# A change to a kernel

A Trainium2 kernel in raw Bass. Each change is traced through the code before it is run; then its result is given, and at the end why.

## The inputs

From the reference program:

~~~python
kernel_name = 'mk_gps_d1_gnn_r16_3d0857'
~~~

The reference program's inputs, by name, type and shape:

~~~text
x: float32 [3125, 256]
src: int32 [100000]
dst: int32 [100000]
edge_attr_3: float32 [100000, 3]
L0_gnn_W1: float32 [256, 259]
L0_gnn_b1: float32 [256]
L0_gnn_W2: float32 [256, 512]
L0_mix_Wq: float32 [4, 256, 256]
L0_mix_Wk: float32 [4, 256, 256]
L0_mix_Wv: float32 [4, 256, 256]
L0_mix_Wo: float32 [4, 256, 256]
L0_mix_bo: float32 [4, 256]
L0_mix_ln1_g: float32 [4, 256]
L0_mix_ln1_b: float32 [4, 256]
L0_mix_W1: float32 [4, 256, 1024]
L0_mix_b1: float32 [4, 1024]
L0_mix_W2: float32 [4, 1024, 256]
L0_mix_b2: float32 [4, 256]
L0_mix_ln2_g: float32 [4, 256]
L0_mix_ln2_b: float32 [4, 256]
L0_ffn_gate_w: float32 [256, 16]
L0_ffn_gate_b: float32 [16]
L0_ffn_w1: float32 [16, 256, 512]
L0_ffn_b1: float32 [16, 512]
L0_ffn_w2: float32 [16, 512, 256]
L0_ffn_b2: float32 [16, 256]
L0_ffn_gamma: float32 [256]
L0_ffn_beta: float32 [256]
~~~

## The kernel

This version passes the check below. Parts that the changes do not touch are left out, as marked.

~~~python
import concourse.bass as bass
from concourse import mybir
from contextlib import ExitStack
INPUTS = ['x', 'src', 'dst', 'edge_attr_3', 'L0_gnn_W1', 'L0_gnn_b1', 'L0_gnn_W2',
          'L0_mix_Wq', 'L0_mix_Wk', 'L0_mix_Wv', 'L0_mix_Wo', 'L0_mix_bo', 'L0_mix_ln1_g', 'L0_mix_ln1_b',
          'L0_mix_W1', 'L0_mix_b1', 'L0_mix_W2', 'L0_mix_b2', 'L0_mix_ln2_g', 'L0_mix_ln2_b',
          'L0_ffn_gate_w', 'L0_ffn_gate_b', 'L0_ffn_w1', 'L0_ffn_b1', 'L0_ffn_w2', 'L0_ffn_b2',
          'L0_ffn_gamma', 'L0_ffn_beta']
def build(nc, x, src, dst, edge_attr, gnn_W1, gnn_b1, gnn_W2,
          Wq, Wk, Wv, Wo, bo, ln1_g, ln1_b, W1, b1, W2, b2, ln2_g, ln2_b,
          gate_w, gate_b, ew1, eb1, ew2, eb2, gamma, beta, out):
    f32, f32r, bf16, i32 = mybir.dt.float32, mybir.dt.float32r, mybir.dt.bfloat16, mybir.dt.int32
    ALU, ACT, AX = mybir.AluOpType, mybir.ActivationFunctionType, mybir.AxisListType
    ds = bass.ds
    N, D = x.shape
    T = 125
    NT = N // T
    GT = 5
    NG = NT // GT
    KD = D // 128
    L = Wq.shape[0]
    H, DH = 8, D // 8
    FF = W1.shape[2]
    NF = FF // 128
# ... lines 25 to 32 left out
    NS = E // SE
    EP = 100
    EC = NS // EP
    NPAIR = NS + NT - 1
    PG = 2
    NEG = NPAIR // PG
    PQ = NPAIR // EC
    AC = EC * ST
    ROUNDS = -(-NS * NT // NPAIR)
    EA = 3
    NE, F = ew1.shape[0], ew1.shape[2]
    NFE = F // 128
    SL = 128
    SPLIT = ((0, 112), (112, T))
    MT = (2 * N + NE * (SL - 1)) // SL
# ... lines 48 to 57 left out
    with ExitStack() as ctx:
        def sb(name, shape, dt=f32):
            return ctx.enter_context(nc.sbuf_tensor(name, shape, dt))
# ... lines 61 to 65 left out
        def sem(name):
            return ctx.enter_context(nc.semaphore(name))
        X = sb("X", [T, NT * D])
        agg = sb("agg", [T, NT * D])
        ident = sb("ident", [128, 128])
# ... lines 71 to 89 left out
        inv_tile = over("inv_tile", [T, 2, NT, 2 * MT], bf16)
        PAD = PC[0][1] * T
        TTW = GT * T + 1
        TT = sb("TT", [128, KD, TTW])
        xT_all = over("xT", [128, 2, KD, 128], f32)
        xT_room = sb("xT_room", [128, 2 * KD * 128])
        QT = sb("QT", [128, KD, GT * T])
        V5 = sb("V5", [T, GT, KD, 129])
# ... lines 98 to 104 stand in the diff
        mvA = sb("mvA", [T, NT, 2])
        stdA = sb("stdA", [T, NT])
# ... lines 107 to 148 left out
        rounds_i = sb("rounds_i", [1, 1], i32)
        bank = [pb(f"bank{i}", [128, 512]) for i in range(8)]
        edge_bank, sum_bank = (bank[1], bank[2]), bank[3]
        RING = [bank[4], bank[6], bank[7]]
        ROW = [bank[5], bank[0]]
        SC = hid[:, :, :].rearrange("p f n -> p (f n)")
# ... lines 155 to 193 left out
        tok_p = sb("tok_p", [T, 1])
        tok_t = sb("tok_t", [T, NT])
# ... lines 196 to 205 left out
        iota_e = sb("iota_e", [T, NE])
# ... lines 207 to 213 left out
        NTE, GTE = NT * NE, GT * NE
        sel12 = router[:, 0:2 * NTE]
# ... lines 216 to 229 stand in the diff
        XB = 4
        W1e = [W1_s[:, :, F * i:F * i + F] for i in range(2)] + [
# ... lines 232 to 238 stand in the diff
        hT = [QT[:, i, 0:NFE * SL].rearrange("p (c n) -> p c n", n=SL) for i in range(2)]
        yo = [sb("yo0", [128, D])[:, :], eT[:, 1, D:2 * D]]
# ... lines 241 to 247 left out
        chosen = agg[:, 0:NT * MT].bitcast(bf16).rearrange("p (k t m) -> p k t m", k=2, m=MT)
# ... lines 249 to 252 left out
        consts, cdep, wparts_done, ws_done, wT_T, wT_cp = (sem(n) for n in ("consts", "cdep", "wparts_done", "ws_done", "wT_T", "wT_cp"))
# ... lines 254 to 273 left out
        b_stat, b_aggr, b_std, b_rstd = (sem(n) for n in ("b_stat", "b_aggr", "b_std", "b_rstd"))
        l_init, k_max, m_new, nb_done, cd_done, m_cp, corr_done = (sem(n) for n in (
            "l_init", "k_max", "m_new", "nb_done", "cd_done", "m_cp", "corr_done"))
        cn_done, rk_done = sem("cn_done"), sem("rk_done")
        q_max, q_exp, q_sum, q_rec, q_norm = (sem(n) for n in ("q_max", "q_exp", "q_sum", "q_rec", "q_norm"))
        edges_done, x_added, zn_made = sem("edges_done"), sem("x_added"), sem("zn_made")
        c_ss, c_nrm, c_rn, c_y, c_stat, c_aggr, c_std, c_rstd = (sem(n) for n in (
# ... lines 281 to 286 stand in the diff
        y_out, row_made, w_made, w_slots, y_sum = (sem(n) for n in ("y_out", "row_made", "w_made", "w_slots", "y_sum"))
        sum_out = [sem(f"sum_out{i}") for i in range(2)]
        rows_back = [sem(f"rows_back{g}") for g in range(NG)]
        f_n, out_done = sem("f_n"), sem("out_done")
# ... lines 291 to 296 left out
        LNU = 2 * KD
        RING_GA = 4 + LNU + GT
        RP = ((0, 2), (2, 3), (3, 5))
        NRP = len(RP)
# ... lines 301 to 308 left out
        RING_E, ROW_E = RING_C + 3 * NRP * NG, ROW_C + (NRP + 1) * NG
        ring_x = [RING_C + 2 * NRP * g + NRP * max(g - 2, 0) for g in range(NG)]
        ring_agg = [u + NRP for u in ring_x]
        ring_z = [ring_agg[g + 2] + NRP if g + 2 < NG else RING_E - NRP * (NG - g) for g in range(NG)]
        row_out = [ROW_C + NRP * g + max(g - 1, 0) for g in range(NG)]
        row_gate = [row_out[g + 2] - 1 if g + 2 < NG else ROW_E - (NG - g) for g in range(NG)]
# ... lines 315 to 324 stand in the diff
            return ring_k(l, NG) + RING_MP + sum(RING_GP[:g])
        def row_k(l, g):
            return ROW_A + l * ROW_L + g * ROW_GA
# ... lines 328 to 334 stand in the diff
            return 3 + NG + sum(1 + (n + 2 < NG) for n in range(g))
# ... lines 336 to 364 left out
        def pe_edges(ge, group, s, first=False):
# ... lines 366 to 392 left out
        def dve_edges(e, ge, group, s, first=False, last=False):
# ... lines 394 to 425 left out
        def sp_attr(ge, e, s, first=False):
# ... lines 427 to 467 left out
        def pool_tables_a(r):
# ... lines 469 to 477 left out
        def pe_tables(r):
# ... lines 479 to 487 left out
        def act_tables(r):
            nc.scalar.wait_ge(t_T, r * 3 + 1)
            nc.scalar.activation(blk_row[0:1, :], bank[6][0:1, 0:NPAIR], ACT.Copy).then_inc(t_cp, 1)
            for n, (b, to) in enumerate(((1, src_T), (3, dst_T))):
                nc.scalar.wait_ge(t_T, r * 3 + 2 + n)
                for c in range(EC):
                    nc.scalar.activation(to[:, ST * PQ * c:ST * PQ * (c + 1)].rearrange("p (q i) -> p i q", i=ST),
                                         bank[b + c][0:ET, 0:ST * PQ].rearrange("p (i q) -> p i q", i=ST), ACT.Copy).then_inc(t_cp, 1)
        def sp_tables(r):
            by_tile = attr_d.rearrange("(c q) i r e -> c i q (r e)", q=PQ)
            for c in range(AC):
                nc.sync.wait_ge(a_split, r * (4 * AC) + 4 * c + 4)
                for i in range(3):
                    nc.sync.dma_start(by_tile[c // ST, c % ST][:, 9 * i * ET:9 * (i + 1) * ET],
# ... lines 502 to 510 stand in the diff
                    first(r)
                    if middle is not None:
                        with eng.Fori(1, NEG - 1) as e:
                            middle(e, r * NEG + e)
                    last(r)
        block = ctx.enter_context(nc.Block())
        @block.sync
        def _(sp):
# ... lines 519 to 552 left out
            def load(dst_ap, src_ap, s):
                sp.dma_start(dst_ap, src_ap).then_inc(s, 16)
            def attr_group(group, e):
                for s in range(PG):
                    sp_attr(group * PG + s, e * PG + s, s)
# ... lines 558 to 583 left out
            for a, b in SPLIT:
                sp.dma_start(y_d[1][0:N, :].rearrange("(t p) d -> p t d", p=T)[a:b],
                             zeros[a:b, :].unsqueeze(1).to_broadcast([b - a, NT, D])).then_inc(y_out, 16)
# ... lines 587 to 592 stand in the diff
            attr_steps(EG_FIRST * PG + PG, EG_FIRST * PG + PG + ST_A)
            for l in range(L):
                attr_steps(step_k(l, 0) + (PG if l == 0 else 0), step_k(l, NG) + 1)
# ... lines 596 to 598 left out
                else:
                    sp.wait_ge(cn_done, L + 1)
# ... lines 601 to 603 left out
                attr_steps(step_k(l, NG) + 1, step_k(l + 1, 0))
                if l + 1 < L:
                    sp.wait_ge(row_full, row_k(l + 1, 0))
# ... lines 607 to 616 stand in the diff
            sp.wait_ge(ring_full, ring_x[0] + NRP)
            load_rows(XN_B[2], xn_d, 2, rows_back[2])
            sp.wait_ge(edges_done, 1)
            load_rows(X_B[3], x, 3, x_in[3])
            for i in range(2):
                sp.dma_start(y_d[i][N:N + SL, :], gam_s[:, :]).then_inc(y_out, 16)
            sp.wait_ge(ring_full, ring_x[1] + NRP)
# ... lines 624 to 629 stand in the diff
                    sp.dma_start(zn_d[g * GT * T:(g + 1) * GT * T, :].rearrange("(t p) d -> p t d", p=T)[a:b],
                                 agg[a:b, g * GT * D:(g + 1) * GT * D].rearrange("p (t d) -> p t d", d=D)).then_inc(zn_out, 16)
                for a, b in SPLIT:
                    sp.dma_start(y_d[0][g * GT * T:(g + 1) * GT * T, :].rearrange("(t p) d -> p t d", p=T)[a:b],
# ... lines 634 to 655 stand in the diff
                for i in range(2):
# ... lines 657 to 664 left out
        def _(pool):
# ... lines 666 to 682 left out
            pool.affine_select(out=hm, in_=hm, compare_op=ALU.is_ge, fill=0.0, base=DH - 1,
                               pattern=[[DH, 128 // DH], [0, DH]], channel_multiplier=-1).then_inc(consts, 1)
            pool.iota(iota_n[:, :], [[1, T]], base=0, channel_multiplier=0, allow_small_or_imprecise_dtypes=True).then_inc(consts, 1)
            pool.iota(iota_s[:, :], [[1, SL]], base=0, channel_multiplier=0, allow_small_or_imprecise_dtypes=True).then_inc(consts, 1)
            pool.iota(spare_row[:, :], [[0, 1]], base=N, channel_multiplier=1, allow_small_or_imprecise_dtypes=True).then_inc(consts, 1)
            pool.iota(tok_p[:, :], [[0, 1]], base=-T, channel_multiplier=1, allow_small_or_imprecise_dtypes=True).then_inc(consts, 1)
            pool.iota(tok_t[:, :], [[1, NT]], base=1, channel_multiplier=0, allow_small_or_imprecise_dtypes=True).then_inc(consts, 1)
# ... lines 690 to 696 stand in the diff
            pool.memset(arest[:, 3:5, :], 0.0).then_inc(zmade, 1)
            pool.memset(agg[:, :], 0.0).then_inc(consts, 1)
# ... lines 699 to 715 left out
            def gathers(e):
                for j in range(PG * ST):
                    if j % 2 == 0:
                        pool.wait_ge(z_done, e * (2 * PG) + j // 2 + 1)
# ... lines 720 to 738 stand in the diff
                if m >= XB:
                    pool.wait_ge(ring_full, RING_E + 1 + max(2 * (m - XB) - 1, 0))
                pool.indirect_dma_start(xs[m % XB], None, zn_d[:, :],
                                        bass.IndirectOffsetOnAxis(ap=slot_tok[:, m:m + 1], axis=0)).then_inc(xs_in[m % XB], 16)
# ... lines 743 to 752 left out
            for m in range(MT):
                if m + XB < MT:
                    slot_rows(m + XB)
                if m % 8 == 4 and m // 8 < NG:
                    part = tile(X, m // 8 * GT, GT).rearrange("p (t d) -> p t d", d=D)
                    pool.tensor_tensor(part, part, bet_s[0:T, :].unsqueeze(1).to_broadcast([T, GT, D]), ALU.add).then_inc(xb_done, 1)
                add_rows(m)
        @block.scalar
# ... lines 761 to 768 stand in the diff
                act.wait_ge(wT_T, 2 + i)
                act.activation(W2T[:, 2 * i:2 * i + 2, :].rearrange("p k d -> p (k d)"), bank[7 if i == 0 else 5][:, :], ACT.Copy).then_inc(wT_cp, 1)
            def std(to, var, s):
                act.activation(to, var, ACT.Sqrt, bias=epsc[0:T, :]).then_inc(s, 1)
            def features(u, loc, gain, shift):
                for pc, (a, b) in enumerate(PC):
                    for k in range(KD):
                        i = KD * pc + k
                        act.wait_ge(ring_full, u + i + 1)
                        act.activation(TT[:, k, TT_PIECES[pc]], RING[(loc + i) % 3][:, 0:(b - a) * T], ACT.Identity,
                                       bias=shift(k), scale=gain(k)).then_inc(ring_act, 1)
# ... lines 780 to 786 stand in the diff
                for j in range(GT):
                    act.wait_ge(hn_done, g * GT + j + 1)
                    act.activation(tile(X, g * GT + j), hn[:, j, :], ACT.Copy).then_inc(xcopied, 1)
                    copy_tile(g * GT + j, j, TT[:, :, j * T:(j + 1) * T], T)
            act.wait_ge(ws_done, 49)
            act.activation(Wst[:, :], bank[5][:, :].bitcast(bf16), ACT.Copy).then_inc(wT_cp, 1)
            act_tables(0)
            act.wait_ge(par_in, (4 * L + L) * 16)
            def edges(group, s):
                act_edges(group * PG + s, s)
            def both(group):
                for s in range(PG):
# ... lines 799 to 804 stand in the diff
                def ln_col(l, w, k):
# ... lines 806 to 829 left out
                for g in range(NG):
                    u0, q0 = ring_k(l, g), l * (2 * NG) + g * 2
                    for pc, (a, b) in enumerate(PC):
                        act.wait_ge(cd_done, q0 + pc + 1)
                        act.activation(corr[:, pc, :], cdiff[:, pc, :], ACT.Exp).then_inc(corr_done, 1)
# ... lines 835 to 841 stand in the diff
                    for j in range(GT):
# ... lines 843 to 859 left out
                for g in range(NG):
                    u0, e0 = ring_p(l, g), step_p(l, g)
                    for f in range(NF):
                        for pc, (a, b) in enumerate(PC):
                            u = u0 + 2 * f + pc
                            act.wait_ge(ring_full, u + 1)
                            act.activation(hid[:, f, a * T:b * T], RING[(u - RING_A) % 3][:, 0:(b - a) * T], ACT.Gelu,
                                           bias=b1_s[:, l * NF + f:l * NF + f + 1]).then_inc(ring_act, 1)
# ... lines 868 to 890 left out
            def pairs_T(u, to):
                for i, (a, b) in enumerate(RP):
                    act.wait_ge(ring_full, u + i + 1)
# ... lines 894 to 902 stand in the diff
                    for j in range(a, b):
                        act.activation(sqj[:, j, :], HLB[g % 2][:, j, :], ACT.Square, accum_out=ss[:, j:j + 1]).then_inc(c_ss, 1)
                act.wait_ge(c_ss, g * GT + GT)
                act.activation(nrm[:, :], ss[:, :], ACT.Sqrt).then_inc(c_nrm, 1)
            pairs_T(ring_agg[0], TT)
# ... lines 908 to 936 stand in the diff
                for t in range(XB):
                    expert_tile(i * XB + (1 + t), (1 + t) % XB)
            for m in range(MT - XB + 1, MT):
# ... lines 940 to 943 left out
        @block.tensor
# ... lines 945 to 951 stand in the diff
                    ins = pe.transpose(bank[6][:, 256 * k + 128 * h:256 * k + 128 * h + 128], gW1[:, h, 128 * k:128 * k + 128], ident[:, :])
# ... lines 953 to 971 left out
            def tile_T(u, loc, rows, parts=T):
                to = slot(u, loc)
# ... lines 974 to 976 left out
            def row(u, loc, products, cols=D, parts=T):
                to = row_slot(u, loc)
# ... lines 979 to 981 left out
            def rows(u, loc, i, products):
                a, b = RP[i]
                to = row_slot(u + i, loc + i)
# ... lines 985 to 1006 left out
            def edges(group, s, first=False):
                pe_edges(group * PG + s, group, s, first=first)
            def both(group, first=False):
                for s in range(PG):
                    edges(group, s, first=first and s == 0)
# ... lines 1012 to 1017 stand in the diff
                pe.wait_ge(ring_act, u - 1)
                return RING[(u - RING_A) % 3]
# ... lines 1020 to 1022 left out
            def rows_at(u, i, products, inner=None):
                a, b = RP[i]
                to = row_of(u + i)
# ... lines 1026 to 1032 left out
            def normalised_T(n, u):
                for pc, (a, b) in enumerate(PC):
                    for k in range(KD):
                        to = ring(u + KD * pc + k)
# ... lines 1037 to 1042 left out
            for l in range(L):
# ... lines 1044 to 1047 left out
                def queries_T(g):
                    pe.wait_ge(q_norm, l * NG + g + 1)
                    for j in range(GT):
                        to = ring(ring_qT(l, g) + j)
# ... lines 1052 to 1065 left out
                for g in range(NG):
                    u0, r0 = ring_k(l, g), row_k(l, g)
                    pe.wait_ge(ring_act, u0 + 1)
                    for pc, (a, b) in enumerate(PC):
                        for h in range(KD):
                            to = ring(u0 + 2 * pc + h)
                            for k in range(KD):
                                ins = pe.matmul(to[:, 0:(b - a) * T], Wk_s[:, k, 128 * h:128 * h + 128], TT[:, k, TT_PIECES[pc]],
                                                start=k == 0, stop=k == KD - 1)
# ... lines 1075 to 1081 stand in the diff
                    for pc, (a, b) in enumerate(PC):
                        for j in range(a, b):
                            pe.wait_ge(ring_act, u0 + (2 * pc + 3))
                            to = ring(u0 + LNU + 4 + j)
# ... lines 1086 to 1089 left out
                    for pc, (a, b) in enumerate(PC):
                        to = row_of(r0 + NRP + pc)
# ... lines 1092 to 1104 left out
                to = ring(uM)
# ... lines 1106 to 1121 left out
                for g in range(NG):
                    u0, e0, r2 = ring_p(l, g), step_p(l, g), row_f2(l, g)
                    for f in range(NF):
                        part = slice(128 * f, 128 * f + 128)
                        for pc, (a, b) in enumerate(PC):
                            if f == 0:
                                pe.wait_ge(ring_act, ring_h2(l, g) + (KD * pc + KD + 1))
                            to = ring(u0 + 2 * f + pc)
# ... lines 1130 to 1158 left out
            def pairs_T(u, rows):
                for i, (a, b) in enumerate(RP):
                    to = ring(u + i)
                    for k in range(KD):
                        for j in range(a, b):
                            at = (k * (b - a) + j - a) * T
                            ins = pe.transpose(to[:, at:at + T], rows(j)[:, 128 * k:128 * k + 128], ident[0:T, 0:T])
                    ins.then_inc(ring_full, 1)
            def graph_T(g):
# ... lines 1168 to 1175 stand in the diff
                pe.wait_ge(t_cp, r * 5 + 5)
                pe.sem_inc(settle_pe, 1)
                both(r * NEG, first=True)
# ... lines 1179 to 1185 stand in the diff
                pairs_T(ring_agg[g], lambda j: tile(agg, g * GT + j))
            def graph_rows(g):
                for i in range(NRP):
                    pe.wait_ge(ring_act, ring_agg[g] + i + 2)
                    rows_at(row_out[g], i, lambda j: [(QT[:, k, j * T:(j + 1) * T], W2T[:, k, :]) for k in range(KD)]
                            + [(TT[:, k, j * T:(j + 1) * T], W2T[:, KD + k, :]) for k in range(KD)])
            def gate(g):
                pe.wait_ge(zn_made, g * GT + GT)
                pairs_T(ring_z[g], lambda j: tile(agg, g * GT + j))
                to = row_of(row_gate[g])
                for j in range(GT):
                    pe.wait_ge(ring_act, ring_z[g] + pair_of(j) + 2)
                    for k in range(KD):
                        ins = pe.matmul(to[0:T, j * NE:(j + 1) * NE], eT[:, k, j * T:(j + 1) * T], gw_s[:, k, :], start=k == 0, stop=k == KD - 1)
                ins.then_inc(row_full, 1)
            def ranks(g):
                pe.wait_ge(r_mask, g + 1)
                part = slice(g * GTE, (g + 1) * GTE)
                pe.matmul(bank[1][0:T, part], tri[:, :], mask[:, part], start=True, stop=False)
                pe.matmul(bank[1][0:T, part], ones[0:T, 0:T], counted[:, part], start=False, stop=True)
            for g in range(NG):
                if g:
                    graph_T(g)
                sums_T(g)
                if g >= 2:
# ... lines 1211 to 1223 stand in the diff
                    ins = pe.matmul(RING[2][:, 0:2 * MT], inv_row[:, k, t, :], inv_tile[:, k, t, :], start=k == 0 and t == 0,
                                    stop=k == 1 and t == NT - 1)
                ins.then_inc(inv_done, 1)
            def slots_T(mi, s):
                pe.wait_ge(xs_in[s], mi * 16 + 16)
                for k in range(KD):
# ... lines 1230 to 1236 stand in the diff
                                        start=k == 0, stop=k == KD - 1)
                ins.then_inc(ring_full, 1)
            def down(m, mi, s):
                pe.wait_ge(w2_in[s], mi * 32 + 32)
# ... lines 1241 to 1244 left out
            def expert_tile(m, mi, s, first=False, last=False):
                u = m * 2 + (RING_E + 1)
                pe.wait_ge(ring_act, u + 1 if first else u)
                if not last:
                    slots_T(mi + (s + 1) // XB, (s + 1) % XB)
                up(mi, s)
                if not first:
                    pe.wait_ge(ring_act, u + 1)
                    down(m - 1, mi - (s == 0), (s - 1) % XB)
# ... lines 1254 to 1271 left out
        def _(dve):
# ... lines 1273 to 1278 left out
            chain = [0]
            def link(ins):
# ... lines 1281 to 1287 stand in the diff
            link(dve.tensor_reduce(hl[:, EC:2 * EC], dt, AX.X, ALU.min))
            link(dve.tensor_tensor(above, hl[:, :].unsqueeze(2).to_broadcast([EP, 2 * EC, NT - 1]),
                                   thr[:, :].unsqueeze(1).to_broadcast([EP, 2 * EC, NT - 1]), ALU.is_ge))
# ... lines 1291 to 1362 left out
            def edges(e, group, s, first=False, last=False):
                dve_edges(e * PG + s, group * PG + s, group, s, first=first, last=last)
            def both(e, group, first=False, last=False):
                for s in range(PG):
                    edges(e, group, s, first=first and s == 0, last=last and s == PG - 1)
# ... lines 1368 to 1371 left out
            for e in range(EG_FIRST):
                both(e, e, first=e == 0)
# ... lines 1374 to 1381 stand in the diff
                dve.wait_ge(a_std, n)
# ... lines 1383 to 1385 left out
            for l in range(L):
# ... lines 1387 to 1442 left out
                for g in range(NG):
# ... lines 1444 to 1446 left out
                    for pc, (a, b) in enumerate(PC):
# ... lines 1448 to 1458 left out
                        dve.scalar_tensor_tensor(cdiff[:, pc, :], mO[:, :], SCALE, nb[:, pc, :], ALU.mult, ALU.add).then_inc(cd_done, 1)
                        dve.wait_ge(cd_done, q0 + pc + 1)
                        dve.tensor_copy(mO[:, :], mN[:, :]).then_inc(m_cp, 1)
                        for i in ((0, 1), (2,))[pc]:
                            c, d = RP[i]
# ... lines 1464 to 1470 stand in the diff
                    if g == 0 and l > 0:
                        inverse_std(NG - 2, NG, l * A_STD + 1)
                    step(eg + 1)
                    for pc in range(2):
# ... lines 1475 to 1477 left out
                        for h in range(KD):
                            ins = dve.scalar_tensor_tensor(ctxS[:, h, :], ctxS[:, h, :], corr[:, pc, h:h + 1],
# ... lines 1480 to 1505 left out
                for g in range(NG):
# ... lines 1507 to 1538 left out
                    if l + 1 < L:
                        row_stats(g, r2, 1, st5, a_stat)
# ... lines 1541 to 1548 stand in the diff
                dve_acc(r * NPAIR + (NPAIR - 1), block_of(NPAIR - 1))
            def tables(r):
# ... lines 1551 to 1557 stand in the diff
            steps = [0]
            def then(ins):
                steps[0] += 1
                ins.then_inc(r_step, 1)
                dve.wait_ge(r_step, steps[0])
# ... lines 1563 to 1594 left out
            def top_two(g):
# ... lines 1596 to 1611 left out
                for t in range(g * GT, (g + 1) * GT):
                    add = dve.tensor_tensor(counted[:, (t + 1) * NE:(t + 2) * NE], counted[:, t * NE:(t + 1) * NE],
# ... lines 1614 to 1631 left out
            then(dve.tensor_scalar(te_i[:, :], bank[1][0:T, NTE:NTE + NE], float(SL - 1), None, ALU.add))
# ... lines 1633 to 1638 stand in the diff
                                   ste[:, :].unsqueeze(1).to_broadcast([T, NT, NE]), ALU.add))
            then(dve.tensor_tensor(chosen_at.rearrange("p (k n) -> p k n", k=2), sel12.rearrange("p (k n) -> p k n", k=2),
                                   slotp.unsqueeze(1).to_broadcast([T, 2, NTE]), ALU.mult))
            then(dve.tensor_reduce(posf[:, :], chosen_at.rearrange("p (k e) -> p k e", e=NE), AX.X, ALU.add))
            dve.tensor_copy(pos[:, :], posf[:, :]).then_inc(r_pos, 1)
            dve.wait_ge(r_pos, 1)
            dve.tensor_scalar(at_i[:, :], pos[:, :], 7, None, ALU.logical_shift_right)
            then(dve.tensor_scalar(row_i[:, :], pos[:, :], SL - 1, None, ALU.bitwise_and))
# ... lines 1647 to 1652 stand in the diff
                              at_b[:, :].unsqueeze(2).to_broadcast([T, 2 * NT, MT]), ALU.is_equal).then_inc(r_split, 1)
# ... lines 1654 to 1668 stand in the diff
            dve.tensor_scalar(slot_t[:, :], slot_t[:, :], 0.0, spare_row[:, :], ALU.is_equal, ALU.mult).then_inc(row_made, 1)
            dve.wait_ge(r_exp, 1)
# ... lines 1671 to 1731 left out
~~~

## The check

Each version is built for the chip and then run in the instruction-level simulator with its race detector on. The run must end, and the outputs must be finite and agree with the reference within bounds. A version can fail by a data race, a semaphore race, a deadlock, NaN or inf, wrong values, a read of memory that it has not written, or a refusal by the build. The simulator fills memory that was never written with NaN and refuses most reads of bytes that still belong to an earlier tile.

## Change 1, to the kernel above

~~~diff
--- before.py
+++ after.py
@@ -98,7 +98,6 @@
         eT = sb("eT", [128, KD, GT * T])
         hid = sb("hid", [128, NF, GT * T])
         M_s = sb("M_s", [128, KD, D])
-        b1_all = sb("b1_all", [128, NE * NFE])
         st5 = sb("st5", [T, GT, 6])
         mv5 = sb("mv5", [T, GT, 2])
         std5 = sb("std5", [T, GT])
@@ -216,14 +215,18 @@
         mask, counted = router[:, 2 * NTE:3 * NTE], router[:, 3 * NTE:4 * NTE + NE]
         lg2, rtmp = (router[:, 4 * NTE + NE + GTE * i:4 * NTE + NE + GTE * (i + 1)] for i in range(2))
         chosen_at, slotp = SC[0:T, 0:2 * NTE], SC[0:T, 2 * NTE:3 * NTE]
-        jt = sb("jt", [T, MT])
-        ejc = SC[0:1, 3 * GT * D:3 * GT * D + MT * NE].rearrange("p (m e) -> p m e", e=NE)
         te = sb("te", [T, NE])
         ce = sb("ce", [T, NE])
         ste = sb("ste", [T, NE])
         onee = sb("onee", [T, NT])
-        ejf = sb("ejf", [1, MT])
-        ej_row = sb("ej_row", [1, MT], i32)
+        ejf = sb("ejf", [MT, 1])
+        ej_col = sb("ej_col", [MT, 1], i32)
+        ce_off = sb("ce_off", [MT, NE])
+        ej_hot = sb("ej_hot", [MT, NE])
+        ej_junk = sb("ej_junk", [MT, NE])
+        hotT = sb("hotT", [NE, MT])
+        eb1_s = SC[0:NE, 4 * KD * F:4 * KD * F + F]
+        b1_t = sb("b1_t", [128, NFE, MT])
         te_i, te_s = (sb(n, [T, NE], i32) for n in ("te_i", "te_s"))
         posf = sb("posf", [T, 2 * NT])
         pos = sb("pos", [T, 2 * NT], i32)
@@ -232,7 +235,6 @@
             SC[:, KD * F * i:KD * F * (i + 1)].rearrange("p (k f) -> p k f", f=F) for i in range(2)]
         W2e = [W2_s[:, NFE * i:NFE * i + NFE, :] for i in range(2)] + [
             SC[:, 2 * KD * F + NFE * D * i:2 * KD * F + NFE * D * (i + 1)].rearrange("p (c d) -> p c d", d=D) for i in range(2)]
-        b1e = [sb(f"b1e{i}", [128, NFE]) for i in range(XB)]
         b2e = [brow[:, D * i:D * i + D] for i in range(XB)]
         xs = [sb(f"xs{i}", [128, D])[:, :] for i in range(2)] + [TT[:, i, 0:D] for i in range(2)]
         xT = [xT_all[:, i, :, :] for i in range(2)]
@@ -281,6 +283,7 @@
             "c_ss", "c_nrm", "c_rn", "c_y", "c_stat", "c_aggr", "c_std", "c_rstd"))
         r_step, r_e21, r_exp, r_rank, r_pos, r_split, r_half = (sem(n) for n in (
             "r_step", "r_e21", "r_exp", "r_rank", "r_pos", "r_split", "r_half"))
+        r_hot = sem("r_hot")
         xb_done, ej_done, inv_done, inv_cp = sem("xb_done"), sem("ej_done"), sem("inv_done"), sem("inv_cp")
         b1_in, eb_out = sem("b1_in"), sem("eb_out")
         xs_in, w1_in, w2_in = ([sem(f"{n}_in{i}") for i in range(XB)] for n in ("xs", "w1", "w2"))
@@ -315,10 +318,10 @@
         HN_L = 3 * NT
         EG_FIRST = 2
         ST_A, ST_M = 2, 4
-        ST_K = [2, 2, 3, 2, 2]
+        ST_K = [[2, 3 - l % 2, 3, 2, 2] for l in range(L)]
         ST_P = [8, 8, 8, 8, 7]
-        ST_L = sum(ST_K) + ST_M + sum(ST_P)
-        EG_LAST = (EG_FIRST * PG + ST_A + L * ST_L) // PG
+        ST_B = [EG_FIRST * PG + ST_A + sum(sum(n) + ST_M + sum(ST_P) for n in ST_K[:l]) for l in range(L + 1)]
+        assert ST_B[L] == NPAIR
         def ring_k(l, g):
             return RING_A + l * RING_L + LNU + g * RING_GA
         def ring_p(l, g):
@@ -328,7 +331,7 @@
         def row_p(l, g):
             return row_k(l, NG) + ROW_MP + sum(ROW_GP[:g])
         def step_k(l, g):
-            return EG_FIRST * PG + ST_A + l * ST_L + sum(ST_K[:g])
+            return ST_B[l] + (sum(ST_K[l][:g]) if l < L else 0)
         def step_p(l, g):
             return step_k(l, NG) + ST_M + sum(ST_P[:g])
         def set_p(g):
@@ -502,9 +505,10 @@
                                       ATS[c % AB].rearrange("p r e -> p (r e)")).then_inc(a_out[c % AB], 16)
             for i in range(AB):
                 nc.sync.wait_ge(a_out[i], r * (len(range(i, AC, AB)) * 48) + len(range(i, AC, AB)) * 48)
-        def more_rounds(eng, tables, first, middle, last):
+        def round_count(eng):
             eng.wait_ge(rounds_done, 1)
-            rounds = eng.value_load(rounds_i[0:1, 0:1], min_val=1, max_val=ROUNDS)
+            return eng.value_load(rounds_i[0:1, 0:1], min_val=1, max_val=ROUNDS)
+        def more_rounds(eng, rounds, tables, first, middle, last):
             with eng.If(rounds > 1):
                 with eng.Fori(1, rounds) as r:
                     tables(r)
@@ -587,6 +591,7 @@
             def attr_steps(a, b):
                 for ge in range(a, b):
                     sp_attr(ge, ge, ge % PG)
+            rounds = round_count(sp)
             def load_rows(to, rows, g, done):
                 for a, b in SPLIT:
                     sp.dma_start(to[a:b, :, :], rows[g * GT * T:(g + 1) * GT * T, :].rearrange("(t p) d -> p t d", p=T)[a:b]).then_inc(done, 16)
@@ -607,10 +612,9 @@
                     weights_B(l + 1)
             sp.wait_ge(ring_full, ring_p(L - 1, NG - 1) + 2 * NF)
             load_rows(X_B[1], x, 1, x_in[1])
-            attr_steps(step_k(L, 0), NPAIR)
             sp.wait_ge(row_full, ROW_C)
             load_rows(XN_B[1], xn_d, 1, rows_back[1])
-            more_rounds(sp, sp_tables, lambda r: attr_group(r * NEG, 0), lambda e, ge: attr_group(ge, e),
+            more_rounds(sp, rounds, sp_tables, lambda r: attr_group(r * NEG, 0), lambda e, ge: attr_group(ge, e),
                         lambda r: attr_group(r * NEG + (NEG - 1), NEG - 1))
             load_rows(X_B[2], x, 2, x_in[2])
             load_rows(X_B[4], x, 4, x_in[4])
@@ -624,6 +628,8 @@
             load_rows(XN_B[3], xn_d, 3, rows_back[3])
             sp.wait_ge(ring_full, ring_x[2] + NRP)
             load_rows(XN_B[4], xn_d, 4, rows_back[4])
+            sp.wait_ge(edges_done, 1)
+            sp.dma_start(eb1_s, eb1).then_inc(b1_in, 16)
             def keep_rows(g):
                 sp.wait_ge(zn_made, g * GT + GT)
                 for a, b in SPLIT:
@@ -634,22 +640,20 @@
                                  agg[a:b, g * GT * D:(g + 1) * GT * D].rearrange("p (t d) -> p t d", d=D)).then_inc(y_out, 16)
             for g in range(NG):
                 keep_rows(g)
-            def expert_tile(m, s, first=False):
-                ex = sp.value_load(ej_row[0:1, ds(m, 1)], min_val=0, max_val=NE - 1)
-                if not first:
+            def expert_tile(m):
+                s = m % XB
+                ex = sp.value_load(ej_col[m:m + 1, 0:1], min_val=0, max_val=NE - 1)
+                if m >= XB:
                     sp.wait_ge(row_dve, m + (ROW_E + 2 - XB))
                 load(W1e[s], ew1[ds(ex, 1)].rearrange("o (k p) f -> p (o k) f", p=128), w1_in[s])
-                load(b1e[s][:, :], b1_all[:, ds(ex * NFE, NFE)], w1_in[s])
                 load(W2e[s].rearrange("p (h j) d -> p h (j d)", j=2), ew2[ds(ex, 1)].rearrange("o (h p j) d -> p (o h) (j d)", p=128, j=2), w2_in[s])
                 load(b2e[s][0:3, :], erow_d[ds(ex, 1)].rearrange("o r d -> (o r) d"), w2_in[s])
-            sp.wait_ge(b1_in, 16)
             sp.wait_ge(eb_out, 16)
             sp.wait_ge(ej_done, 1)
-            for s in range(XB):
-                expert_tile(s, s, first=True)
-            with sp.Fori(1, MT // XB) as i:
-                for s in range(XB):
-                    expert_tile(i * XB + s, s)
+            for m in range(MT):
+                if m == 2:
+                    sp.wait_ge(r_pos, 1)
+                expert_tile(m)
             for i in range(2):
                 sp.wait_ge(sum_out[i], MT // 2 * 16)
             for g in range(NG):
@@ -690,7 +694,6 @@
             pool.iota(iota_e[:, :], [[1, NE]], base=-NE, channel_multiplier=0, allow_small_or_imprecise_dtypes=True).then_inc(consts, 1)
             pool.iota(thr[:, :], [[T, NT - 1]], base=T, channel_multiplier=0, allow_small_or_imprecise_dtypes=True).then_inc(consts, 1)
             pool.iota(thr2[:, :], [[NPAIR, ROUNDS]], base=0, channel_multiplier=0, allow_small_or_imprecise_dtypes=True).then_inc(consts, 1)
-            pool.iota(jt[:, :], [[1, MT]], base=0, channel_multiplier=0, allow_small_or_imprecise_dtypes=True).then_inc(consts, 1)
             pool.iota(pid[:, :], [[PQ, EC]], base=0, channel_multiplier=1, allow_small_or_imprecise_dtypes=True).then_inc(consts, 1)
             pool.memset(brow[:, :], 0.0).then_inc(brow_z, 1)
             pool.memset(arest[:, 0:3, :], 1.0).then_inc(zmade, 1)
@@ -720,19 +723,16 @@
                     at = e * PG * ST + j
                     pool.indirect_dma_start(G[:, j, :], None, P_d[:, :],
                                             bass.IndirectOffsetOnAxis(ap=src_T[:, at:at + 1], axis=0)).then_inc(g_in[j], 16)
+            rounds = round_count(pool)
             for e in range(NEG):
                 gathers(e)
             pool.sem_inc(st_ready, NEG)
-            more_rounds(pool, pool_tables_a, pool_edges, None, lambda r: None)
+            more_rounds(pool, rounds, pool_tables_a, pool_edges, None, lambda r: None)
             for g in range(NG):
                 part = tile(X, g * GT, GT).rearrange("p (j d) -> p j d", d=D)
                 pool.wait_ge(x_in[g], 64)
                 pool.wait_ge(row_dve, row_f2(L - 1, g) + NRP + 1)
                 pool.tensor_tensor(part, part, X_B[g][:, :, :], ALU.add).then_inc(x_added, 1)
-            pool.wait_ge(r_split, 3)
-            for k in range(2):
-                pool.tensor_tensor(inv_tile[:, k, :, MT:2 * MT], chosen[:, k, :, :],
-                                   tok_t[:, :].unsqueeze(2).to_broadcast([T, NT, MT]), ALU.mult).then_inc(r_half, 1)
             pool.wait_ge(inv_done, 3)
             pool.wait_ge(late_in, 64)
             def slot_rows(m):
@@ -761,8 +761,6 @@
         def _(act):
             act.sem_inc(ring_act, 1)
             act.sem_inc(xcopied, GT)
-            with nc.allow_non_contiguous_dma(reason="short vectors to columns"):
-                act.dma_start(b1_all[:, :].rearrange("p (h j) -> p h j", j=2), eb1.rearrange("e (h p j) -> p (e h) j", p=128, j=2)).then_inc(b1_in, 16)
             act.wait_ge(wT_T, 1)
             act.activation(W1T[:, :, :].rearrange("p k d -> p (k d)"), bank[6][:, :], ACT.Copy).then_inc(wT_cp, 1)
             for i in range(2):
@@ -780,7 +778,7 @@
             def copy_tile(u, loc, to, w, parts=128):
                 act.wait_ge(ring_full, u + 1)
                 act.activation(to, RING[loc % 3][0:parts, 0:256].rearrange("p (k n) -> p k n", k=KD)[:, :, 0:w], ACT.Copy).then_inc(ring_act, 1)
-            act.wait_ge(consts, 19)
+            act.wait_ge(consts, 18)
             act.wait_ge(p_mv, NG)
             std(stdA[:, :], mvA[:, :, 1], pstd)
             for g in range(NG):
@@ -799,6 +797,7 @@
                     edges(group, s)
             for e in range(EG_FIRST):
                 both(e)
+            rounds = round_count(act)
             def step(ge):
                 act_edges(ge, ge % PG)
             for l in range(L):
@@ -835,7 +834,7 @@
                         for h in range(KD):
                             act.activation(eT[:, h, a * T:b * T], RING[(u0 + 2 * pc + h - RING_A) % 3][:, 0:(b - a) * T], ACT.Exp,
                                            bias=nb[:, pc, h:h + 1], scale=SCALE).then_inc(ring_act, 1)
-                        if pc == 0 and ST_K[g] == 3:
+                        if pc == 0 and ST_K[l][g] == 3:
                             step(step_k(l, g))
                     first_norm(u0 + 4, u0 + 4 - RING_A)
                     step(step_k(l, g + 1) - 2)
@@ -894,9 +893,7 @@
                     act.activation(to[:, :, a * T:b * T], RING[(u + i - RING_A) % 3][:, 0:KD * (b - a) * T].rearrange("p (k n) -> p k n", k=KD),
                                    ACT.Copy).then_inc(ring_act, 1)
             pairs_T(ring_x[0], QT)
-            for e in range(EG_LAST, NEG):
-                both(e)
-            more_rounds(act, act_tables, lambda r: both(r * NEG), lambda e, ge: both(ge), lambda r: both(r * NEG + (NEG - 1)))
+            more_rounds(act, rounds, act_tables, lambda r: both(r * NEG), lambda e, ge: both(ge), lambda r: both(r * NEG + (NEG - 1)))
             def lengths(g):
                 for i, (a, b) in enumerate(RP):
                     act.wait_ge(row_dve, row_out[g] + i + 2)
@@ -908,29 +905,41 @@
             for g in range(NG):
                 if g + 1 < NG:
                     pairs_T(ring_x[g + 1], QT)
+                    pairs_T(ring_agg[g + 1], TT)
+                if 1 <= g < NG - 1:
+                    pairs_T(ring_z[g - 1], eT)
                 lengths(g)
-                if g + 1 < NG:
-                    pairs_T(ring_agg[g + 1], TT)
-                if g >= 1:
+                if g == NG - 1:
                     pairs_T(ring_z[g - 1], eT)
                 act.wait_ge(c_aggr, g * GT + GT)
                 std(std5[:, :], mv5[:, :, 1], c_std)
             pairs_T(ring_z[NG - 1], eT)
             act.wait_ge(r_e21, 1)
             act.activation(e21[:, :], e21[:, :], ACT.Exp).then_inc(r_exp, 1)
+            act.wait_ge(r_split, 3)
+            act.activation(inv_tile[:, :, :, 0:MT].rearrange("p k t m -> p (k t) m"), chosen[:, :, :, :].rearrange("p k t m -> p (k t) m"),
+                           ACT.Copy, scale=tok_p[:, :]).then_inc(r_half, 1)
+            for t in range(NT):
+                ins = act.activation(inv_tile[:, 1, t, MT:2 * MT], chosen[:, 1, t, :], ACT.Copy, scale=float(t + 1))
+            ins.then_inc(r_half, 1)
+            act.wait_ge(r_hot, 1)
+            act.activation(hotT[:, :], bank[2][0:NE, 0:MT], ACT.Copy).then_inc(r_hot, 1)
+            act.wait_ge(r_hot, 3)
+            act.activation(b1_t[:, :, :].rearrange("p c m -> p (c m)"), bank[2][:, 128:128 + NFE * MT], ACT.Copy).then_inc(r_hot, 1)
+            act.wait_ge(r_hot, 4)
             def slots_T(u, s):
                 act.wait_ge(ring_full, u + 1)
                 act.activation(xT[s][:, :, :], RING[0][:, 0:KD * SL].rearrange("p (k n) -> p k n", k=KD), ACT.Copy).then_inc(ring_act, 1)
-            def hidden(u, s):
+            def hidden(u, s, m):
                 act.wait_ge(ring_full, u + 1)
                 for c in range(NFE):
-                    ins = act.activation(hT[s % 2][:, c, :], RING[1 + s % 2][:, c * SL:(c + 1) * SL], ACT.Relu, bias=b1e[s][:, c:c + 1])
+                    ins = act.activation(hT[s % 2][:, c, :], RING[1 + s % 2][:, c * SL:(c + 1) * SL], ACT.Relu, bias=b1_t[:, c, m:m + 1])
                 ins.then_inc(ring_act, 1)
             def expert_tile(m, s, last=False):
                 u = m * 2 + (RING_E + 1)
                 if not last:
                     slots_T(u, (s + 1) % 2)
-                hidden(u + (0 if last else 1), s)
+                hidden(u + (0 if last else 1), s, m)
             slots_T(RING_E, 0)
             expert_tile(0, 0)
             for i in range(MT // XB - 1):
@@ -945,7 +954,7 @@
         def _(pe):
             pe.sem_inc(s_done, 2)
             pe.sem_inc(cn_done, 1)
-            pe.wait_ge(consts, 19)
+            pe.wait_ge(consts, 18)
             pe.wait_ge(gw_in, 48)
             for k in range(KD):
                 for h in range(KD):
@@ -1012,6 +1021,7 @@
             for e in range(EG_FIRST):
                 both(e, first=e == 0)
             pe.wait_ge(brow_out, 16 + L * 16)
+            rounds = round_count(pe)
             def step(ge):
                 pe_edges(ge, ge // PG, ge % PG)
             def ring(u):
@@ -1075,7 +1085,7 @@
                             ins.then_inc(ring_full, 1)
                         for i in ((0, 1), (2,))[pc]:
                             rows_at(r0, i, lambda j: [(TT[:, k, tt_cols(j)], Wv_s[:, k, :]) for k in range(KD)])
-                        if pc == 0 and ST_K[g] == 3:
+                        if pc == 0 and ST_K[l][g] == 3:
                             step(step_k(l, g))
                     normalised_T(l * SETS + g + 1, u0 + 4)
                     step(step_k(l, g + 1) - 2)
@@ -1168,8 +1178,6 @@
                 pe.wait_ge(rows_back[g], 32)
                 pairs_T(ring_x[g], lambda j: XN_B[g][:, j, :])
             graph_T(0)
-            for e in range(EG_LAST, NEG):
-                both(e)
             pe_sums(NPAIR - 1, 1)
             pe.wait_ge(ring_act, ring_agg[0] + 1)
             def pe_first(r):
@@ -1179,7 +1187,7 @@
             def pe_last(r):
                 both(r * NEG + (NEG - 1))
                 pe_sums(r * NPAIR + (NPAIR - 1), 1)
-            more_rounds(pe, pe_tables, pe_first, lambda e, ge: both(ge), pe_last)
+            more_rounds(pe, rounds, pe_tables, pe_first, lambda e, ge: both(ge), pe_last)
             pe.wait_ge(late_in, 64)
             pe.wait_ge(edges_done, 1)
             def sums_T(g):
@@ -1211,13 +1219,20 @@
                     gate(g - 2)
                 graph_rows(g)
             gate(NG - 2)
-            for g in range(NG - 2):
+            gate(NG - 1)
+            for g in range(NG):
                 ranks(g)
-            gate(NG - 1)
-            ranks(NG - 2)
-            ranks(NG - 1)
             pe.matmul(bank[1][0:T, NTE:NTE + NE], ones[0:T, 0:T], counted[:, NTE:NTE + NE], start=True, stop=True).then_inc(r_rank, 1)
             for k in range(2):
+                if k == 0:
+                    pe.wait_ge(ej_done, 2)
+                    pe.transpose(bank[2][0:NE, 0:MT], ej_hot[:, :], ident[0:MT, 0:MT]).then_inc(r_hot, 1)
+                    pe.wait_ge(r_hot, 2)
+                    pe.wait_ge(b1_in, 16)
+                    for c in range(NFE):
+                        ins = pe.matmul(bank[2][:, 128 + c * MT:128 + (c + 1) * MT], eb1_s[:, c // 2 * 256 + c % 2:c // 2 * 256 + 256:2], hotT[:, :],
+                                        start=True, stop=True)
+                    ins.then_inc(r_hot, 1)
                 pe.wait_ge(inv_cp, k + 2)
                 pe.wait_ge(r_half, k + 1)
                 for t in range(NT):
@@ -1230,7 +1245,7 @@
                     ins = pe.transpose(RING[0][:, SL * k:SL * (k + 1)], xs[s][:, 128 * k:128 * k + 128], ident[:, :])
                 ins.then_inc(ring_full, 1)
             def up(mi, s):
-                pe.wait_ge(w1_in[s], mi * 32 + 32)
+                pe.wait_ge(w1_in[s], mi * 16 + 16)
                 for c in range(NFE):
                     for k in range(KD):
                         ins = pe.matmul(RING[1 + s % 2][:, c * SL:(c + 1) * SL], W1e[s][:, k, c // 2 * 256 + c % 2:c // 2 * 256 + 256:2], xT[s % 2][:, k, :],
@@ -1281,7 +1296,7 @@
                 chain[0] += 1
                 ins.then_inc(base_step, 1)
                 dve.wait_ge(base_step, chain[0])
-            dve.wait_ge(consts, 19)
+            dve.wait_ge(consts, 18)
             dve.wait_ge(dst_in, 16)
             dt = dst_tiles.rearrange("p (c e) -> p c e", e=SE)
             dve.tensor_reduce(hl[:, 0:EC], dt, AX.X, ALU.max)
@@ -1374,8 +1389,9 @@
             for i in range(AB):
                 dve.wait_ge(a_out[i], len(range(i, AC, AB)) * 48)
             dve.wait_ge(xn_out, 32)
+            rounds = round_count(dve)
             def step(ge):
-                edges(ge // PG, ge // PG, ge % PG)
+                edges(ge // PG, ge // PG, ge % PG, last=ge == NPAIR - 1)
             heads = lambda ap: ap.rearrange("p (h d) -> p h d", d=DH)
             all_heads = qe[:, :, :].rearrange("p j (h d) -> p (j h) d", d=DH)
             def inverse_std(a, b, n):
@@ -1464,7 +1480,7 @@
                             dve.wait_ge(row_full, r0 + i + 1)
                             dve.tensor_copy(V5[:, c:d, :, 0:128].rearrange("p j k n -> p (j k) n"),
                                             ROW[(r0 + i - ROW_A) % 2][0:T, 0:(d - c) * D].rearrange("p (k n) -> p k n", n=128)).then_inc(row_dve, 1)
-                        if pc == 0 and ST_K[g] == 3:
+                        if pc == 0 and ST_K[l][g] == 3:
                             step(eg)
                     eg = step_k(l, g + 1) - 2
                     step(eg)
@@ -1541,8 +1557,6 @@
                         row_stats(g, r2, 2, st5, a_stat)
                         aggregate(a_stat, a_aggr, l * NT + g * GT + NT, st5, mv5)
                         keep_stats(g, l * NT + g * GT + NT, a_aggr, a_mv)
-            for e in range(EG_LAST, NEG):
-                both(e, e, last=e == NEG - 1)
             dve_acc(NPAIR - 1, block_of(NPAIR - 1))
             def dve_last(r):
                 both(NEG - 1, r * NEG + (NEG - 1), last=True)
@@ -1551,7 +1565,7 @@
                 dve_tables_a(r)
                 dve_tables_b(r)
                 dve.wait_ge(t_cp, r * 5 + 5)
-            more_rounds(dve, tables, lambda r: both(0, r * NEG, first=True), lambda e, ge: both(e, ge), dve_last)
+            more_rounds(dve, rounds, tables, lambda r: both(0, r * NEG, first=True), lambda e, ge: both(e, ge), dve_last)
             dve.memset(counted[:, 0:NE], 0.0).then_inc(edges_done, 1)
             dve.wait_ge(late_in, 64)
             dve.wait_ge(edges_done, 1)
@@ -1633,6 +1647,10 @@
             then(dve.tensor_scalar(te_s[:, :], te_i[:, :], 7, None, ALU.logical_shift_right))
             then(dve.tensor_copy(te[:, :], te_s[:, :]))
             then(dve.tensor_tensor_scan(ce[:, :], onee[:, 0:NE], te[:, :], 0.0, ALU.mult, ALU.add))
+            then(dve.tensor_scalar(ce_off[:, :], ce[0:MT, :], float(-T), None, ALU.add))
+            then(dve.tensor_scalar(ej_junk[:, :], ce_off[:, :], tok_p[0:MT, :], None, ALU.is_le, ALU.add, accum_out=ejf[:, :]))
+            then(dve.tensor_scalar(ejf[:, :], ejf[:, :], float(NE - 1), None, ALU.min))
+            dve.tensor_copy(ej_col[:, :], ejf[:, :]).then_inc(ej_done, 1)
             then(dve.tensor_tensor(ste[:, :], ce[:, :], te[:, :], ALU.subtract))
             then(dve.tensor_scalar(ste[:, :], ste[:, :], float(SL), None, ALU.mult))
             then(dve.tensor_tensor(slotp.rearrange("p (t e) -> p t e", e=NE), bank[1][0:T, 0:NTE].rearrange("p (t e) -> p t e", e=NE),
@@ -1647,6 +1665,8 @@
             dve.tensor_copy(at_b[:, :], at_i[:, :]).then_inc(r_split, 1)
             dve.tensor_copy(row_b[:, :], row_i[:, :]).then_inc(r_split, 1)
             dve.wait_ge(r_split, 2)
+            then(dve.tensor_scalar(ejf[:, :], ejf[:, :], float(-NE), None, ALU.add))
+            dve.tensor_scalar(ej_hot[:, :], iota_e[0:MT, :], ejf[:, :], None, ALU.is_equal).then_inc(ej_done, 1)
             dve.wait_ge(zn_out, NG * 32)
             dve.wait_ge(y_out, NG * 32 + 64)
             dve.tensor_tensor(chosen[:, :, :, :].rearrange("p k t m -> p (k t) m"), iota_s[:, 0:MT].unsqueeze(1).to_broadcast([T, 2 * NT, MT]),
@@ -1654,15 +1674,11 @@
             def slot_rows(k):
                 dve.tensor_tensor(inv_row[:, k, :, :], iota_s[:, :].unsqueeze(1).to_broadcast([T, NT, SL]),
                                   row_b[:, k * NT:(k + 1) * NT].unsqueeze(2).to_broadcast([T, NT, SL]), ALU.is_equal).then_inc(inv_cp, 1)
+            dve.wait_ge(r_split, 3)
+            dve.tensor_tensor(inv_tile[:, 0, :, MT:2 * MT], chosen[:, 0, :, :], tok_t[:, :].unsqueeze(2).to_broadcast([T, NT, MT]),
+                              ALU.mult).then_inc(inv_cp, 1)
             slot_rows(0)
-            dve.wait_ge(r_split, 3)
-            dve.tensor_scalar(inv_tile[:, :, :, 0:MT].rearrange("p k t m -> p (k t) m"), chosen[:, :, :, :].rearrange("p k t m -> p (k t) m"),
-                              tok_p[:, :], None, ALU.mult).then_inc(inv_cp, 1)
             slot_rows(1)
-            then(dve.tensor_tensor(ejc, ce[0:1, :].unsqueeze(1).to_broadcast([1, MT, NE]),
-                                   jt[0:1, :].unsqueeze(2).to_broadcast([1, MT, NE]), ALU.is_le))
-            then(dve.tensor_reduce(ejf[:, :], ejc, AX.X, ALU.add))
-            dve.tensor_scalar(ej_row[:, :], ejf[:, :], float(NE - 1), None, ALU.min).then_inc(ej_done, 1)
             dve.wait_ge(inv_done, 2)
             then(dve.tensor_copy(slot_t[:, :], RING[2][:, MT:2 * MT]))
             dve.scalar_tensor_tensor(slot_tok[:, :], slot_t[:, :], float(T), RING[2][:, 0:MT], ALU.mult, ALU.add).then_inc(inv_done, 1)
~~~

### Trace

1. Hunks in order.
   - b1_all, jt, ejc, ej_row and b1e go. ej_col, ce_off, ej_hot, ej_junk, hotT, eb1_s (inside SC) and b1_t arrive, plus semaphore r_hot.
   - ST_K becomes per layer; ST_B replaces ST_L and EG_LAST.
   - more_rounds is split, and round_count is read early on SP, Pool, ACT, PE and DVE.
   - The trailing edge loops go.
   - SP loads eb1 and unrolls the expert loads; w1_in counts 16 per tile.
   - Pool loses one iota (consts 18) and the inv_tile product.
   - ACT reorders its transposes, builds most of inv_tile, and copies hotT and b1_t from bank[2].
   - PE moves gate(NG-1), then transposes ej_hot and forms the biases in bank[2].
   - DVE computes expert numbers earlier and writes a quarter of inv_tile.

2. Step counts. EC = NS // 100 and ST_P has five groups, so NT = 25 and NPAIR = NS + 24. Layer sums are 12+4+39 = 55 for even l and 11+4+39 = 54 for odd l. With NS = 200 and L = 4: 6+55+54+55+54 = 224 = NPAIR. The old total was 6+4·54 = 222, which left group 111 to the removed loops. The printed assert guards this.

3. Does each engine perform steps 0..223 once? For l=0, g=1, `ST_K[l][g] == 3` issues step_k, then step_k(l,2)-2 and -1. For l=1 only the last two are issued. ACT, PE and DVE use the same test. SP's `attr_steps(step_k(l, NG) + 1, step_k(l + 1, 0))` ends at ST_B[4] = 224 for l=3. The parity `ge % PG` continues through odd counts. `last=ge == NPAIR - 1` is met at 223, whose s is 1, the same call as before.

4. Can early round_count hang? Each engine waits for rounds_done before most edge steps, and Pool before gathers. The lines that raise rounds_done are left out. Its inputs, thr2 and the dst counts, are table work, which comes before any edge on DVE. Nothing printed makes the count depend on a gather; the rest is not visible.

5. ACT reorder against ring order. PE issues x[g], agg[g], then z[g-2] for g≥2, and z3 and z4 last. ACT now takes x0, agg0; x1, agg1; x2, agg2, z0; x3, agg3, z1; x4, agg4, z2; z3; z4. This agrees with `ring_z[g] = ring_agg[g + 2] + NRP`.
   TT was formerly rewritten after lengths(g). Is graph_rows(g) still reading TT? sums_T(g+1) follows graph_rows(g) on PE, and its ring_full increment is awaited. The Trainium skill states that matmuls complete in program order, so those reads are over.

6. Does z[g-1] before lengths(g) deadlock? gate(g-1) waits zn_made of group g-1. The ACT inputs to that, lengths(g-1) and std, were issued in the previous iteration. At g=4, gate(3) follows graph_rows(4), and ACT keeps z3 after lengths. A cycle needs DVE to finish group g's lengths before normalising g-1; that order is in omitted lines, so this stays a small residue.

7. gate(NG-1) before ranks. ranks use bank[1] and wait r_mask; gate waits zn_made and a row slot. Neither waits r_rank, so the swap closes.

8. Expert numbers. tok_p is p-125 and ce_off is ce-125, so `is_le` gives ce ≤ p; the sum over experts is the old ejf, then min with NE-1. MT is (6250+127·NE)//128, 64 at NE = 16, below T, so `ce[0:MT, :]` and tok_p[0:MT] are in range and already written. ej_col raises ej_done to 1. Later ejf-NE is compared with iota_e = e-NE, a correct one-hot. The ejf rewrite follows the ej_col read on DVE with many awaited instructions between.

9. Biases. Row e of eb1_s, columns c//2*256 + c%2 by 2, equals the old "(h p j)" placement. hotT is [NE, MT], so the output is [128, MT], valid as lhsT.T @ rhs. F = 512 is the width that fits hT and one bank; columns 128+4·64 = 384 fit bank[2]. Every matmul has start=True and no group accumulates, so cleared bits lose nothing.
   r_hot: PE 1, ACT 2, PE 3, ACT 4, each waiting on its predecessor, so no same-bank read and write overlap. Earlier bank[2] edge use precedes edges_done.

10. eb1_s memory. SC expert slots take 0..4096 at F = 512, so eb1_s is 4096..4608, outside W1e[2:4], W2e[2:4] and chosen_at. SP loads it after edges_done, which follows the FFN uses of hid. PE waits b1_in 16, and SP issues the load before keep_rows, so nothing circular. The full X_B and XN_B map is omitted; the old ejc at 3840 suggests three 1280-wide blocks below it.

11. Earlier expert loads. Tiles 0 and 1 go to W1_s and W2_s after ej_done 1. Tile 2 overwrites SC 0.., where chosen_at lives; `if m == 2: sp.wait_ge(r_pos, 1)` comes after posf has read it. The old loads did not wait for PE's inverse products either, so inv_row and inv_tile gain no new writer. Slot reuse keeps `row_dve, m + (ROW_E + 2 - XB)`. One w1_in load gives mi*16+16; w2_in still has two, matching mi*32+32. Unrolled value_load calls at 64 tiles raise a register question that the code does not settle.

12. inv_tile. Lower halves: ACT Copy with scale=tok_p, a [T,1] pointer, which the Trainium skill allows on ACTIVATE; values to -125 are exact in bf16. Upper k=1: scale t+1, to 25. Upper k=0: DVE. PE k=0 needs inv_cp 2 (DVE half and slot_rows(0)) and r_half 1. k=1 needs inv_cp 3 and r_half 2, whose increment is on the last of 25 ACT instructions in a strict FIFO. Every byte is written before its read.

13. Late cycle check. ACT waits r_split 3; DVE raises it without needing ACT after r_exp. PE waits ej_done 2, raised before r_split 3. DVE then waits inv_done 2, and Pool inv_done 3. No loop.

14. Constants and space. One consts iota is removed and the three printed waits fall to 18. Semaphore count rises by one. SBUF growth is about 390 bytes (b1_t 1024, hotT 256, less the old arrays).

15. Weighing. No certain fault is found. The riskiest new access is tile 2's load over SC, closed by the r_pos wait. Residues are DVE's hidden order (step 6), rounds_done (step 4) and unrolled registers (step 11). The forecast is a pass.

Verdict before the run: it passes the check (chance of passing: 75 in 100).

### Result

The version passed the check. It also gave the right result on a Trainium2 chip.

## Why change 1 passed

A near version failed with a data race:

~~~text
RaceCondition: Single-core race (core 0)
WRITE(hid) without proper synchronization with prior op WRITE(hid) that updates b1_in to 16, but this WRITE only waited on b1_in >= 0. Both are SDMA packets (numbered per (queue, engine) ring, over the whole run, in the order their producers registered them): prior is packets on HWDGE queue of SP (qSPDynamicHW) engines 0,1,2,3,4,5,6,7,8,9,10,11,12,13,14,15 (#403 on engine 0); current is packets on HWDGE queue of SP (qSPDynamicHW) engines 0,1,2,3,4,5,6,7,8,9,10,11,12,13,14,15 (#434 on engine 0): the two DMAs spray these bytes over their engines differently (or the simulator does not know which  [cut]
[cut]
~~~

From that version to this one:

~~~diff
--- before.py
+++ after.py
@@ -226,5 +226,5 @@
         ej_junk = sb("ej_junk", [MT, NE])
         hotT = sb("hotT", [NE, MT])
-        eb1_s = SC[0:NE, 3 * GT * D:3 * GT * D + F]
+        eb1_s = SC[0:NE, 4 * KD * F:4 * KD * F + F]
         b1_t = sb("b1_t", [128, NFE, MT])
         te_i, te_s = (sb(n, [T, NE], i32) for n in ("te_i", "te_s"))
~~~

`SC` is a view of `hid`. With D = 128·KD and NFE = F/128, `W2e[3]` begins at 2·KD·F + NFE·D = 3·KD·F and ends at 4·KD·F, exactly where the passing `eb1_s` begins. The spot is therefore disjoint from every expert slot for any F, and the four slots may load without waiting for `b1_in`.

The near version put `eb1_s` at `3 * GT * D`, which is 3840 for GT = 5 and D = 256. With F = 512 that spans 3840..4352, and `W2e[3]` spans 3072..4096, so 256 columns are shared on the first NE partitions. Both writes are SP DMAs: the prior one raises `b1_in` to 16, so it is the `eb1` load. The later one waited on `b1_in >= 0`; the message does not name it, but of the SP loads printed after `eb1`'s only those into `W2e[3]` reach past column 3840, and tile 3's is the first. SP's `ej_done`, `eb_out` and `r_pos` waits do not cover `b1_in`.

The deciding rule is in the Trainium skill's DMA page, and the message applies it to these two SP loads: the writes of two DMAs from one queue are not ordered, and only a completion wait orders them. The earlier kernel kept `ejc` at the same offset safely, because DVE's chained steps finished reading it before raising `ej_done`, and SP loaded only after that.

The trace in hindsight. The forecast was right. Step 10 decided it: the slots take 0..4096 and `eb1_s` takes 4096..4608 at F = 512. The recount agrees, as do 224 steps in step 2, columns up to 384 in step 9, and about 390 bytes in step 14.

Step 15 ranked tile 2's load over `chosen_at` highest; the near version shows that the tighter edge was the end of the last slot, which step 10 had covered. Steps 4 and 6 rested on left-out lines, and step 11 left registers open. The run ended with the right result, so it settles that neither the early round counts, the new transpose order nor the unrolled loads stop this kernel.

To carry over. When a DMA-filled scratch view is placed in a buffer that later DMAs of the same queue also fill, compute both ranges symbolically; where they overlap, look for a wait before the second is issued that covers the first DMA's completion, directly or through an engine that waited for it, and the reads of its data.
